# A change to a kernel

A Trainium2 kernel in Tile for eight cores. Each change is traced through the code before it is run; then its result is given, and at the end why.

## The inputs

From the reference program:

~~~python
kernel_name = 'mk_macaron_d1_jaxref_r4_767e16'
_drawn_inputs = setup_float32
def setup_float32(seed: int=0):
    np.random.seed(seed)
    _w = jnp.asarray
    def _L0_attn_setup():
        import jax, jax.numpy as jnp
        import numpy as np
        EMBED = 256
        HEADS = 16
        key = jax.random.key(0)
        ks = jax.random.split(key, 6)
        N, S = (1, 1024)
        half = EMBED // 2
        x = jax.random.normal(ks[0], (N, S, EMBED), dtype=jnp.float32)
        Wq = jax.random.normal(ks[1], (half, half), dtype=jnp.float32) * 0.02
        Wk = jax.random.normal(ks[2], (half, half), dtype=jnp.float32) * 0.02
        Wv = jax.random.normal(ks[3], (half, half), dtype=jnp.float32) * 0.02
        Wo = jax.random.normal(ks[4], (EMBED, half), dtype=jnp.float32) * 0.02
        bo = jnp.zeros((EMBED,), dtype=jnp.float32)
        return {'x': x, 'Wq': Wq, 'Wk': Wk, 'Wv': Wv, 'Wo': Wo, 'bo': bo}
    _L0_attn_in = _L0_attn_setup()
    def _L0_ffn_setup():
        import jax, jax.numpy as jnp
        import numpy as np
        B, N, D = (4, 512, 256)
        SPARSITY = 0.01
        key = jax.random.key(0)
        k1, k2, k3 = jax.random.split(key, 3)
        x = jax.random.normal(k1, (B, N, D), dtype=jnp.float32)
        spatial = jax.random.normal(k2, (D, D), dtype=jnp.float32) * 0.02
        freq = jnp.fft.fft(spatial, axis=-1)
        k = int(D * SPARSITY)
        mag = jnp.abs(freq)
        kth = jax.lax.top_k(mag, k)[0][:, -1:]
        w_sparse = jnp.where(mag >= kth, freq, 0.0 + 0j)
        bias = jax.random.normal(k3, (D,), dtype=jnp.float32) * 0.01
        return {'x': x, 'w_freq_real': jnp.real(w_sparse).astype(jnp.float32), 'w_freq_imag': jnp.imag(w_sparse).astype(jnp.float32), 'bias': bias}
    _L0_ffn_in = _L0_ffn_setup()
    _d = {'L0_attn_x': _L0_attn_in['x'], 'L0_attn_Wq': _L0_attn_in['Wq'], 'L0_attn_Wk': _L0_attn_in['Wk'], 'L0_attn_Wv': _L0_attn_in['Wv'], 'L0_attn_Wo': _L0_attn_in['Wo'], 'L0_attn_bo': _L0_attn_in['bo'], 'L0_ffn_w_freq_real': _L0_ffn_in['w_freq_real'], 'L0_ffn_w_freq_imag': _L0_ffn_in['w_freq_imag'], 'L0_ffn_bias': _L0_ffn_in['bias']}
    _x0 = _d['L0_attn_x']
    _d['L0_attn_x'] = jax.random.normal(jax.random.fold_in(jax.random.key(0), 1), (8, 512, 256), dtype=_x0.dtype)
    del _x0
    return _d
def setup_float32(seed=0):
    import zlib
    import numpy as np
    out = dict(_drawn_inputs(seed))
    spreads = {'L0_attn_bo': (0.0, 0.1)}
    factors = {'L0_attn_Wq': 8.0,
     'L0_attn_Wk': 8.0,
     'L0_attn_Wv': 8.0,
     'L0_attn_Wo': 8.0,
     'L0_ffn_bias': 6.884}
    for name, (base, spread) in spreads.items():
        noise = np.random.default_rng([zlib.crc32(name.encode()), seed]).standard_normal(out[name].shape)
        drawn = base * np.exp(spread * noise) if base else spread * noise
        out[name] = jnp.asarray(drawn.astype(out[name].dtype))
    for name, factor in factors.items():
        out[name] = (out[name] * factor).astype(out[name].dtype)
    return out
def setup_inputs():
    return {k: jnp.asarray(v).astype(jnp.bfloat16) for k, v in setup_float32(0).items()}
~~~

## The kernel

This version passes the check below.

~~~python
import numpy as np
import ml_dtypes
import concourse.bass as bass
import concourse.tile as tile
from concourse import mybir
BF = mybir.dt.bfloat16
F32 = mybir.dt.float32
ALU = mybir.AluOpType
ACTF = mybir.ActivationFunctionType
PSUM = bass.MemoryType.PSUM
S, D, HD = 512, 256, 128
EPS = 1e-5
BANK = 2048
SAFE_LO, SAFE_HI = 2.0**-90, 2.0**90
def input_shard_spec():
    return {"L0_attn_x": (("core_a", "core_b", "hbm"), None, None)}
def _dft_table():
    n = np.arange(256)
    th = 2.0 * np.pi * ((n[:, None] * n[None, :]) % 256) / 256.0
    c, s = np.cos(th), np.sin(th)
    c1 = c.copy()
    c1[0, :] = 0.0
    first = np.concatenate([c1[:128], s[:128]], axis=1)
    second = np.concatenate([c[128:], s[128:]], axis=1)
    return np.concatenate([first, second, c[:128]], axis=1).astype(ml_dtypes.bfloat16)
def _small_table():
    p = np.arange(128)
    diags = [np.diag(((p % 32) // 8 == j).astype(np.float64)) for j in range(4)]
    rows = np.zeros((128, 256))
    rows[0, :] = 0.5
    rows[1, 128:] = 1.0
    return np.concatenate([np.eye(128)] + diags + [rows], axis=1).astype(ml_dtypes.bfloat16)
def kernel(tc, ins, outs):
    nc = tc.nc
    x_in, out = ins["L0_attn_x"], outs[0]
    dft = nc.inline_tensor(_dft_table(), "dft_table")
    small = nc.inline_tensor(_small_table(), "small_table")
    head_rows = nc.inline_tensor(np.repeat(np.eye(16), 8, axis=0).astype(np.float32), "head_rows")
    groups = [list(range(8))]
    ET = mybir.EngineType
    with (
        tc.sbuf_pool(name="const", bufs=1) as cp,
        tc.sbuf_pool(name="work", bufs=1) as wp,
        tc.sbuf_pool(name="ptiles", bufs=12) as pp,
        tc.sbuf_pool(name="tail", bufs=2) as tp,
        tc.sbuf_pool(name="exact", bufs=1) as xp,
        tc.tile_pool(name="psum", bufs=1, space=PSUM) as ps,
        tc.manual_schedule(engines={ET.PE, ET.Activation, ET.DVE, ET.Pool}),
    ):
        def bank(name, b, shape, dtype=F32):
            return ps.tile(shape, dtype, name=name, offset=b * BANK)
        nc.scalar.preload_act_table_set("natural_log_exp_and_others")
        cs = cp.tile([128, 1280], BF, name="cs")
        wr = cp.tile([128, 2, D], BF, name="wr")
        wi = cp.tile([128, 2, D], BF, name="wi")
        xs = [cp.tile([128, 2, D], BF, name=f"xs{h}") for h in range(2)]
        sm = cp.tile([128, 896], BF, name="sm")
        xv = x_in[0].rearrange("(t p) d -> p t d", p=128)
        nc.sync.dma_start(out=cs[:, 0:512], in_=dft[:, 0:512])
        nc.scalar.dma_start(out=wr[:], in_=ins["L0_ffn_w_freq_real"].rearrange("(t p) o -> p t o", p=128))
        nc.sync.dma_start(out=wi[:], in_=ins["L0_ffn_w_freq_imag"].rearrange("(t p) o -> p t o", p=128))
        nc.scalar.dma_start(out=cs[:, 512:1024], in_=dft[:, 512:1024])
        nc.sync.dma_start(out=xs[0][:], in_=xv[:, 0:2, :])
        nc.scalar.dma_start(out=xs[1][:], in_=xv[:, 2:4, :])
        nc.sync.dma_start(out=sm[:], in_=small[:, :])
        nc.scalar.dma_start(out=cs[:, 1024:1280], in_=dft[:, 1024:1280])
        warm = cp.tile([128, 512], BF, name="warm")
        nc.vector.memset(warm[:], 0.0)
        rows = cp.tile([128, D], BF, name="rows")
        nc.vector.memset(rows[:], 0.0)
        wqkv = cp.tile([128, 3, HD], BF, name="wqkv")
        for i, n in enumerate(["L0_attn_Wq", "L0_attn_Wk", "L0_attn_Wv"]):
            nc.gpsimd.dma_start(out=wqkv[:, i, :], in_=ins[n][:, :])
        nc.gpsimd.dma_start(out=rows[0:1, :], in_=ins["L0_ffn_bias"][None, :])
        nc.gpsimd.dma_start(out=rows[1:2, :], in_=ins["L0_attn_bo"][None, :])
        wo = cp.tile([128, 2, HD], BF, name="wo")
        nc.sync.dma_start(out=wo[:], in_=ins["L0_attn_Wo"].rearrange("(t p) h -> p t h", p=128))
        bias_b = cp.tile([128, D], BF, name="bias_b")
        nc.sync.dma_start(out=bias_b[:], in_=ins["L0_ffn_bias"][None, :].to_broadcast((128, D)))
        bo_b = cp.tile([128, D], BF, name="bo_b")
        nc.sync.dma_start(out=bo_b[:], in_=ins["L0_attn_bo"][None, :].to_broadcast((128, D)))
        ident = sm[:, 0:128]
        diags = sm[:, 128:640]
        selectors = (sm[:, 640:768], sm[:, 768:896])
        eps_t = cp.tile([128, 1], F32, name="eps_t")
        nc.vector.memset(eps_t[:], EPS)
        nhalf = cp.tile([128, 1], F32, name="nhalf")
        nc.vector.memset(nhalf[:], -0.5)
        vm = cp.tile([128, 4, 4, HD], BF, name="vm")
        om = cp.tile([128, 4, HD], BF, name="om")
        off = cp.tile([128, 128], BF, name="off")
        off_last = cp.tile([128, 64], BF, name="off_last")
        ones = cp.tile([128, 64], BF, name="ones")
        nc.vector.memset(ones[:], 1.0)
        nc.vector.memset(vm[:], 0.0)
        nc.vector.memset(om[:], 0.0)
        for j in range(4):
            nc.vector.memset(om[:, j, :].rearrange("p (c e) -> p c e", e=32)[:, :, 8 * j : 8 * j + 8], 1.0)
        hb = cp.tile([128, D], F32, name="hb")
        z1 = [wp.tile([128, D], BF, name=f"z1_{t}") for t in range(4)]
        z1t = [wp.tile([128, 2, 256], BF, name=f"z1t{h}") for h in range(2)]
        mm_w = [wp.tile([128, D], BF, name=f"mm_w{i}") for i in range(2)]
        womat = wp.tile([128, 2 * D], BF, name="womat")
        wqm = wp.tile([128, 512], BF, name="wqm")
        wkvt = wp.tile([128, 2, HD], BF, name="wkvt")
        win = wp.tile([128, 2, D], BF, name="win")
        at = [wp.tile([128, 512], BF, name=f"at{i}") for i in range(2)]
        x1c = [wp.tile([128, D], BF, name=f"x1c{t}") for t in range(4)]
        x1ct = wp.tile([128, 2, S], BF, name="x1ct")
        z2 = [wp.tile([128, HD], BF, name=f"z2_{t}") for t in range(4)]
        z2t = [wp.tile([128, n], BF, name=f"z2t_{i}") for i, n in enumerate((128, 128, 256))]
        kt_s = [wp.tile([128, n], BF, name=f"kt_{i}") for i, n in enumerate((128, 128, 256))]
        qm = [wp.tile([128, 4, 128], BF, name=f"qm{b}") for b in range(4)]
        mv1 = [wp.tile([128, 2, 2], F32, name=f"mv1_{h}") for h in range(2)]
        rs1 = [wp.tile([128, 2], F32, name=f"rs1_{h}") for h in range(2)]
        mv2 = [wp.tile([128, 2], F32, name=f"mv2_{t}") for t in range(4)]
        rs2 = [wp.tile([128, 1], F32, name=f"rs2_{t}") for t in range(4)]
        def z2t_of(t):
            return z2t[t][:] if t < 2 else z2t[2][:, (t - 2) * 128 : (t - 1) * 128]
        def k_of(t):
            return kt_s[t][:] if t < 2 else kt_s[2][:, (t - 2) * 128 : (t - 1) * 128]
        def rstd(dst, var, on_act=True):
            if on_act:
                nc.scalar.activation(dst, var, ACTF.Ln, bias=eps_t[0 : dst.shape[0], :])
                nc.scalar.activation(dst, dst, ACTF.Exp, scale=-0.5)
            else:
                nc.gpsimd.tensor_scalar(out=dst, in0=var, scalar1=EPS, scalar2=1.0, op0=ALU.add, op1=ALU.mult)
                nc.gpsimd.tensor_tensor(out=dst, in0=dst, in1=nhalf[0 : dst.shape[0], :], op=ALU.pow)
        def stats(dst, src, name):
            st = wp.tile([128, 6], F32, name=name)
            nc.vector.bn_stats(out=st[:], in_=src)
            return lambda: nc.vector.bn_aggr(out=dst, in_=st[:])
        def xhat(t):
            h, n = divmod(t, 2)
            nc.vector.tensor_scalar(
                out=z1[t][:], in0=xs[h][:, n, :], scalar1=mv1[h][:, n, 0:1], scalar2=rs1[h][:, n : n + 1],
                op0=ALU.subtract, op1=ALU.mult,
            )
        def mm(out_, lhsT, rhs, start, stop, **kw):
            nc.tensor.matmul(out_, lhsT=lhsT, rhs=rhs, start=start, stop=stop, skip_group_check=True, **kw)
        wps = bank("wps", 7, [128, 512])
        for _ in range(5):
            mm(wps[:], warm[:, 0:128], warm[:], True, True)
        nc.vector.tensor_scalar(out=win[:], in0=wi[:], scalar1=-1.0, scalar2=None, op0=ALU.mult)
        pa = [bank(f"pa{i}", i, [128, 512]) for i in range(2)]
        for kt in range(2):
            c0 = 512 * kt
            for ot in range(2):
                mm(pa[ot][:], wr[:, kt, ot * 128 : ot * 128 + 128], cs[:, c0 : c0 + 512], kt == 0, False)
            for ot in range(2):
                osl = slice(ot * 128, ot * 128 + 128)
                mm(pa[ot][:, 0:256], wi[:, kt, osl], cs[:, c0 + 256 : c0 + 512], False, kt == 1)
                mm(pa[ot][:, 256:512], win[:, kt, osl], cs[:, c0 : c0 + 256], False, kt == 1)
        ag = [stats(mv1[0][:, n, :], xs[0][:, n, :], f"st1_{n}") for n in range(2)]
        ag[0]()
        ag[1]()
        rstd(rs1[0][:], mv1[0][:, :, 1])
        ag2 = stats(mv1[1][:, 0, :], xs[1][:, 0, :], "st1_2")
        nc.scalar.copy(out=at[0][:], in_=pa[0][:])
        nc.scalar.copy(out=at[1][:], in_=pa[1][:])
        xhat(0)
        xhat(1)
        ag3 = stats(mv1[1][:, 1, :], xs[1][:, 1, :], "st1_3")
        ag2()
        ag3()
        pwq = bank("pwq", 2, [128, 512])
        mm(pwq[:], wqkv[:, 0, :], diags, True, True)
        x1t = [bank("x1_0", 6, [128, D]), bank("x1_1", 7, [128, D])]
        x1 = [x1t[0][:], x1t[1][:]]
        def x1_pre(t, dst, with_bo, start, q0=0, qn=128):
            h, n = divmod(t, 2)
            mm(dst, ident[:, q0 : q0 + qn], xs[h][:, n, :], start, False)
            mm(dst, selectors[with_bo][:, 0:qn], rows[:], False, False)
        def x1_main(t, dst, stop, q0=0, qn=128):
            h, n = divmod(t, 2)
            for dt in range(2):
                mm(dst, z1t[h][:, dt, n * 128 + q0 : n * 128 + q0 + qn], mm_w[dt][:], False, stop and dt == 1)
        def heat(n, b, name):
            ph = bank(name, b, [128, 512])
            for _ in range(n):
                mm(ph[:], warm[:, 0:128], warm[:], True, True)
        def z1_transpose(h):
            pt = bank(f"pt{h}", 3, [128, 4, 128], BF)
            for n in range(2):
                for dt in range(2):
                    nc.tensor.transpose(pt[:, 2 * dt + n, :], z1[2 * h + n][:, dt * 128 : dt * 128 + 128], ident)
            return z1t[h][:], pt[:].rearrange("p (d n) f -> p d (n f)", d=2)
        o_, i_ = z1_transpose(0)
        nc.scalar.copy(out=o_, in_=i_)
        rstd(rs1[1][:], mv1[1][:, :, 1])
        pm = [bank(f"pm{i}", 4 + i, [128, D]) for i in range(2)]
        for n, (ot, ri) in enumerate([(0, 1), (0, 0), (1, 1), (1, 0)]):
            for jt in range(2):
                lo = ri * 256 + jt * 128
                if ri == 1:
                    rhs = cs[:, 512 * ot + 256 : 512 * ot + 512]
                else:
                    rhs = cs[:, 1024:1280] if ot == 0 else cs[:, 512:768]
                mm(pm[jt][:], at[ot][:, lo : lo + 128], rhs, n == 0, n == 3)
        nc.scalar.mul(out=mm_w[0][:], in_=pm[0][:], mul=0.5 / 256)
        nc.vector.tensor_scalar(out=mm_w[1][:], in0=pm[1][:], scalar1=0.5 / 256, scalar2=None, op0=ALU.mult)
        pw = bank("pw", 0, [128, 256], BF)
        for i in range(2):
            nc.tensor.transpose(pw[:, i * 128 : i * 128 + 128], wqkv[:, 1 + i, :], ident)
        for t in range(2):
            x1_pre(t, x1[t], False, True)
        nc.scalar.copy(out=wqm[:], in_=pwq[:])
        nc.scalar.copy(out=wkvt[:], in_=pw[:].rearrange("p (a b) -> p a b", a=2))
        xhat(2)
        xhat(3)
        for t in range(2):
            x1_main(t, x1[t], True)
        x1t.append(bank("x1_23", 4, [128, 2, D]))
        x1 += [x1t[2][:, 0, :], x1t[2][:, 1, :]]
        o_, i_ = z1_transpose(1)
        for t in (2, 3):
            x1_pre(t, x1[t], False, t == 2)
        def ln2_stats(t):
            return stats(mv2[t][:], x1[t], f"st2_{t}")
        def z2_of(t):
            nc.vector.tensor_scalar(
                out=z2[t][:], in0=x1[t][:, 0:HD], scalar1=mv2[t][:, 0:1], scalar2=rs2[t][:],
                op0=ALU.subtract, op1=ALU.mult,
            )
        def centred(t):
            nc.vector.scalar_tensor_tensor(
                out=x1c[t][:], in0=x1[t], scalar=mv2[t][:, 0:1], in1=bo_b[:], op0=ALU.subtract, op1=ALU.add
            )
        ln2_stats(0)()
        rstd(rs2[0][:], mv2[0][:, 1:2])
        ag = ln2_stats(1)
        nc.vector.tensor_copy(out=o_, in_=i_)
        ag()
        rstd(rs2[1][:], mv2[1][:, 1:2])
        heat(1, 1, "ph0")
        z2_of(0)
        z2_of(1)
        def z2_transpose(b, tiles):
            pz = bank(f"pz{tiles[0]}", b, [128, len(tiles), 128], BF)
            for n, t in enumerate(tiles):
                nc.tensor.transpose(pz[:, n, :], z2[t][:], ident)
            return pz
        pz = z2_transpose(0, [0])
        nc.scalar.copy(out=z2t[0][:], in_=pz[:, 0, :])
        for t in (2, 3):
            x1_main(t, x1[t], True)
        pz1 = z2_transpose(5, [1])
        ln2_stats(2)()
        rstd(rs2[2][:], mv2[2][:, 1:2], False)
        pq = [bank(f"pq0_{i}", 1 + i, [128, 2, 128]) for i in range(2)]
        pk = bank("pk0", 3, [128, 128])
        for i in range(2):
            for j in range(2):
                jj = 2 * i + j
                mm(pq[i][:, j, :], wqm[:, jj * 128 : jj * 128 + 128], z2t[0][:], j == 0, True)
            if i == 0:
                mm(pk[:], wkvt[:, 0, :], z2t[0][:], True, True)
        nc.vector.tensor_copy(out=qm[0][:, 0:2, :], in_=pq[0][:])
        nc.scalar.copy(out=kt_s[0][:], in_=pk[:])
        nc.scalar.copy(out=qm[0][:, 2:4, :], in_=pq[1][:])
        heat(2, 0, "ph1")
        nc.vector.tensor_copy(out=z2t[1][:], in_=pz1[:, 0, :])
        ln2_stats(3)()
        rstd(rs2[3][:], mv2[3][:, 1:2], False)
        blocks = [(0, 128), (128, 128), (256, 128), (384, 64), (448, 64)]
        units = []
        for b, (q0, qn) in enumerate(blocks):
            kn = 128 // qn
            units += [(b, list(range(k, k + kn)), ip) for k in range(0, 4, kn) for ip in range(2)]
        slots = [0, 1, 0, 1] + [(2, 0, 1)[i % 3] for i in range(len(units))]
        pts = {}
        def emit_e(u):
            if u >= len(units):
                return
            b, kts, ip = units[u]
            q0, qn = blocks[b]
            e = bank(f"e{u}", 2 * slots[u], [128, 2, 512])
            for n, kt in enumerate(kts):
                for a in range(2):
                    rsl = slice(32 * (2 * ip + a), 32 * (2 * ip + a) + 32)
                    mm(
                        e[:, a, n * 4 * qn : (n + 1) * 4 * qn].rearrange("p (j q) -> p j q", j=4), k_of(kt)[rsl, :],
                        qm[q0 // 128][rsl, :, q0 % 128 : q0 % 128 + qn], n == 0, True,
                    )
            p = pp.tile([128, 2, 512], BF, name="p", tag="p")
            pieces = len(kts) if u == len(units) - 1 else 1
            for c in range(pieces):
                csl = slice(c * 512 // pieces, (c + 1) * 512 // pieces)
                nc.scalar.activation(p[:, :, csl], e[:, :, csl], ACTF.Exp, scale=0.25)
            pts[u] = p
        def emit_av(us, od):
            for n, kt in enumerate(units[us[0]][1]):
                for j in range(4):
                    for kind in range(2):
                        for u in us:
                            b, _, ip = units[u]
                            qn = blocks[b][1]
                            for a in range(2):
                                csl = slice(32 * (2 * ip + a), 32 * (2 * ip + a) + 32)
                                lhsT = vm[:, j, kt, csl] if kind == 0 else om[:, j, csl]
                                lo = (n * 4 + j) * qn
                                mm(
                                    od[csl, kind, 0:qn], lhsT, pts[u][:, a, lo : lo + qn],
                                    kt == 0 and j == 0 and kind == 0, True, tile_position=(0, csl.start),
                                )
        emit_e(0)
        emit_e(1)
        pk = bank("pk1", 5, [128, 128])
        mm(pk[:], wkvt[:, 0, :], z2t[1][:], True, True)
        nc.vector.tensor_copy(out=kt_s[1][:], in_=pk[:])
        z2_of(2)
        centred(0)
        heat(2, 5, "ph2")
        z2_of(3)
        emit_e(2)
        pz = z2_transpose(5, [2, 3])
        centred(2)
        nc.vector.tensor_copy(out=z2t[2][:], in_=pz[:].rearrange("p a b -> p (a b)"))
        od = bank("od0", 6, [128, 2, 128])
        def busy(od, n, start=False):
            for _ in range(n):
                mm(od[:].rearrange("p a b -> p (a b)"), warm[:, 0:128], warm[:, 0:256], start, True)
        busy(od, 2, True)
        emit_e(3)
        pk = bank("pk23", 5, [128, 256])
        mm(pk[:], wkvt[:, 0, :], z2t[2][:], True, True)
        centred(3)
        nc.vector.tensor_copy(out=kt_s[2][:], in_=pk[:])
        busy(od, 2)
        def values(b):
            pv = bank("pv", b, [128, 4, HD])
            for t in range(4):
                mm(pv[:, t, :], z2t_of(t), wkvt[:, 1, :], t == 0, True)
            for j in range(4):
                nc.vector.tensor_copy(
                    out=vm[:, j, :, :].rearrange("p t (c e) -> p (t c) e", e=32)[:, :, 8 * j : 8 * j + 8],
                    in_=pv[:].rearrange("p t (c e) -> p (t c) e", e=32)[:, :, 8 * j : 8 * j + 8],
                )
        def queries(b, bk):
            pq_ = bank(f"pq{b}", bk, [128, 4, 128])
            for j in range(4):
                mm(pq_[:, j, :], wqm[:, j * 128 : j * 128 + 128], z2t_of(b), j == 0, True)
            nc.vector.tensor_copy(out=qm[b][:], in_=pq_[:])
        centred(1)
        emit_e(4)
        values(7)
        busy(od, 2)
        def wo_m():
            pwm = bank("pwm", 7, [128, 2 * D])
            for et in range(2):
                mm(pwm[:, et * 128 : et * 128 + 128], wo[:, et, :], ident, et == 0, True)
            for et in range(2):
                mm(pwm[:, D:], wo[:, et, :], mm_w[et][:], False, et == 1)
            nc.vector.tensor_copy(out=womat[:], in_=pwm[:])
        def x1c_transpose(dt):
            pc = bank(f"pc{dt}", 7, [128, S], BF)
            for t in range(4):
                nc.tensor.transpose(pc[:, t * 128 : t * 128 + 128], x1c[t][:, dt * 128 : dt * 128 + 128], ident)
            nc.vector.tensor_copy(out=x1ct[:, dt, :], in_=pc[:])
        last = len(blocks) - 1
        def norm(b, od, between=None):
            qn = blocks[b][1]
            src_d, src_o = od[:, 1, 0:qn], od[:, 0, 0:qn]
            if b < last:
                ods = tp.tile([128, 2, qn], F32, name="ods", tag=f"ods{qn}")
                nc.vector.tensor_copy(out=ods[:], in_=od[:, :, 0:qn])
                src_d, src_o = ods[:, 1, :], ods[:, 0, :]
                if between:
                    between()
            rd = tp.tile([128, qn], F32, name="rd", tag=f"rd{qn}")
            nc.vector.reciprocal(out=rd[:], in_=src_d)
            att = tp.tile([128, qn], BF, name="att", tag=f"att{qn}")
            nc.vector.tensor_mul(out=att[:], in0=src_o, in1=rd[:])
            clamped = tp.tile([128, qn], F32, name="clamped", tag=f"clamped{qn}")
            nc.gpsimd.tensor_scalar(
                out=clamped[:], in0=rd[:], scalar1=SAFE_LO, scalar2=SAFE_HI, op0=ALU.max, op1=ALU.min
            )
            to = off_last[:] if b == last else off[:, 0:qn] if b == 0 else clamped[:]
            nc.gpsimd.tensor_tensor(out=to, in0=rd[:], in1=clamped[:], op=ALU.subtract)
            if 0 < b < last:
                nc.gpsimd.tensor_tensor(out=off[:, 0:qn], in0=off[:, 0:qn], in1=clamped[:], op=ALU.add)
            if b == last and between:
                between()
            return b, att
        pxs = {}
        def finish_pre(b, bk):
            q0, qn = blocks[b]
            t, o = divmod(q0, 128)
            if b == last:
                px = [bank(f"px{b}_{i}", bk + i, [128, D])[0:qn, :] for i in range(2)]
            else:
                both = bank(f"px{b}", bk, [128, 2, D])
                px = [both[0:qn, i, :] for i in range(2)]
            x1_pre(t, px[0], True, True, o, qn)
            x1_main(t, px[0], False, o, qn)
            for dt in range(2):
                mm(px[1], x1ct[:, dt, q0 : q0 + qn], mm_w[dt][:], b == last and dt == 0, False)
            pxs[b] = px
        def finish_a(b, att):
            qn = blocks[b][1]
            px = pxs[b]
            for i in range(2):
                mm(px[i], att[:], womat[:, i * D : (i + 1) * D], False, True)
            st3 = tp.tile([128, 6], F32, name="st3", tag="st3")
            mv3 = tp.tile([128, 2], F32, name="mv3", tag="mv3")
            rs3 = tp.tile([128, 1], F32, name="rs3", tag="rs3")
            x2h = tp.tile([128, D], F32, name="x2h", tag="x2h")
            nc.vector.bn_stats(out=st3[0:qn, :], in_=px[0])
            nc.vector.bn_aggr(out=mv3[0:qn, :], in_=st3[0:qn, :])
            rstd(rs3[0:qn, :], mv3[0:qn, 1:2], b == last)
            nc.vector.tensor_add(out=x2h[0:qn, :], in0=px[0], in1=hb[0:qn, :])
            return b, rs3, x2h
        def exchange(src, dst, repeat="R p f -> S p R f"):
            with tc.collective(replica_groups=groups, shared_outs=[dst[:]], sems=1) as cc:
                (recv,) = cc.sems
                inc = cc.remote_dma_broadcast_einops(dst[:], src[:], remote_sem=recv, repeat=repeat)
                cc.wait_inc(recv, inc, acquire=[dst[:]])
        evs = {}
        def finish_b(b, rs3, x2h):
            q0, qn = blocks[b]
            px = pxs.pop(b)
            w = D + 2 * (b == last)
            ob = wp.tile([qn, w], BF, name=f"ob{b}")
            if b == last:
                pf = bank("pf", 2, [128, 192])
                junk = wp.tile([qn, 192], BF, name="junk")
                mm(pf[0:qn, 0:128], ones[:, 0:qn], off[:], True, True)
                mm(pf[0:qn, 128:192], ones[:, 0:qn], off_last[:], False, True)
                nc.scalar.activation(
                    junk[:], pf[0:qn, :], ACTF.Identity, accum_out=ob[:, D:w].bitcast(F32)
                )
            nc.vector.scalar_tensor_tensor(
                out=ob[:, 0:D], in0=px[1], scalar=rs3[0:qn, :], in1=x2h[0:qn, :], op0=ALU.mult, op1=ALU.add
            )
            ev = wp.tile([qn, 8, w], BF, name=f"ev{b}")
            exchange(ob, ev)
            nc.sync.dma_start(out=out[:, q0 : q0 + qn, :].rearrange("r p d -> p r d"), in_=ev[:, :, 0:D])
            evs[b] = ev
        def exact():
            hm = xp.tile([128, 16], F32, name="hm")
            xob = xp.tile([128, 4, D], BF, name="xob")
            xev = xp.tile([128, 8, 4, D], BF, name="xev")
            nc.sync.dma_start(out=hm[:], in_=head_rows[:, :])
            qa = xp.tile([128, 4, 128], BF, name="qa")
            ka = xp.tile([128, S], BF, name="ka")
            va = xp.tile([128, 4, HD], BF, name="va")
            acc = xp.tile([128, 4, 128], F32, name="acc")
            qh = xp.tile([128, 4, 128], BF, name="qh")
            for i, (k0, kn) in enumerate(((0, 128), (128, 128), (256, 256))):
                nc.scalar.copy(out=ka[:, k0 : k0 + kn], in_=kt_s[i][:])
            nc.gpsimd.memset(acc[:], 0.0)
            nc.gpsimd.tensor_tensor(out=va[:], in0=vm[:, 0, :, :], in1=vm[:, 1, :, :], op=ALU.add)
            for j in (2, 3):
                nc.gpsimd.tensor_tensor(out=va[:], in0=va[:], in1=vm[:, j, :, :], op=ALU.add)
            for b in range(4):
                nc.gpsimd.tensor_tensor(out=qa[:, b, :], in0=qm[b][:, 0, :], in1=qm[b][:, 1, :], op=ALU.add)
                for j in (2, 3):
                    nc.gpsimd.tensor_tensor(out=qa[:, b, :], in0=qa[:, b, :], in1=qm[b][:, j, :], op=ALU.add)
            with tc.For_i(0, 16) as h:
                rows_h = hm[:, bass.ds(h, 1)]
                nc.vector.tensor_scalar(out=qh[:], in0=qa[:], scalar1=rows_h, scalar2=None, op0=ALU.mult)
                for b in range(4):
                    e = bank(f"xe{b}", b % 2, [128, S])
                    mm(e[:], qh[:, b, :], ka[:], True, True)
                    top = xp.tile([128, 1], F32, name=f"top{b}")
                    den = xp.tile([128, 1], F32, name=f"den{b}")
                    pe = xp.tile([128, S], F32, name=f"pe{b}")
                    pn = xp.tile([128, S], BF, name=f"pn{b}")
                    pnt = xp.tile([128, 4, 128], BF, name=f"pnt{b}")
                    nc.vector.tensor_reduce(out=top[:], in_=e[:], op=ALU.max, axis=mybir.AxisListType.X)
                    nc.vector.tensor_scalar(out=top[:], in0=top[:], scalar1=-0.25, scalar2=None, op0=ALU.mult)
                    nc.scalar.activation(pe[:], e[:], ACTF.Exp, bias=top[:], scale=0.25, accum_out=den[:])
                    nc.vector.reciprocal(out=den[:], in_=den[:])
                    nc.vector.tensor_scalar(out=pn[:], in0=pe[:], scalar1=den[:], scalar2=None, op0=ALU.mult)
                    pt_ = bank(f"xt{b}", 2 + b % 2, [128, 4, 128], BF)
                    for kt in range(4):
                        nc.tensor.transpose(pt_[:, kt, :], pn[:, kt * 128 : kt * 128 + 128], ident)
                    nc.vector.tensor_copy(out=pnt[:], in_=pt_[:])
                    po = bank(f"xo{b}", 4 + b % 2, [128, 128])
                    for kt in range(4):
                        mm(po[:], va[:, kt, :], pnt[:, kt, :], kt == 0, kt == 3)
                    nc.vector.scalar_tensor_tensor(
                        out=acc[:, b, :], in0=po[:], scalar=rows_h, in1=acc[:, b, :], op0=ALU.mult, op1=ALU.add
                    )
            for b in range(4):
                att = xp.tile([128, 128], BF, name=f"xatt{b}")
                nc.vector.tensor_copy(out=att[:], in_=acc[:, b, :])
                px = bank(f"xpx{b}", 7, [128, 2, D])
                x1_pre(b, px[:, 0, :], True, True)
                x1_main(b, px[:, 0, :], False)
                for dt in range(2):
                    mm(px[:, 1, :], x1ct[:, dt, b * 128 : b * 128 + 128], mm_w[dt][:], False, False)
                for i in range(2):
                    mm(px[:, i, :], att[:], womat[:, i * D : (i + 1) * D], False, True)
                st = xp.tile([128, 6], F32, name=f"xst{b}")
                mv = xp.tile([128, 2], F32, name=f"xmv{b}")
                rs = xp.tile([128, 1], F32, name=f"xrs{b}")
                x2h = xp.tile([128, D], F32, name=f"xx2h{b}")
                nc.vector.bn_stats(out=st[:], in_=px[:, 0, :])
                nc.vector.bn_aggr(out=mv[:], in_=st[:])
                rstd(rs[:], mv[:, 1:2])
                nc.vector.tensor_add(out=x2h[:], in0=px[:, 0, :], in1=hb[:])
                nc.vector.scalar_tensor_tensor(
                    out=xob[:, b, :], in0=px[:, 1, :], scalar=rs[:], in1=x2h[:], op0=ALU.mult, op1=ALU.add
                )
            exchange(xob, xev, "R p b f -> S p R b f")
            for b in range(4):
                nc.sync.dma_start(
                    out=out[:, b * 128 : b * 128 + 128, :].rearrange("r p d -> p r d"), in_=xev[:, :, b, :]
                )
        half = pend = None
        for n in range(16):
            us = (2 * n, 2 * n + 1)
            b = units[2 * n][0]
            if n and units[2 * n - 1][0] != b:
                od = bank(f"od{b}", 6, [128, 2, 128])
            for u in {0: (5, 6), 1: (7, 8), 2: (), 3: (10,)}.get(n, (2 * n + 3, 2 * n + 4)):
                if u < 31:
                    emit_e(u)
            if n < 15:
                emit_av(us, od)
            if n == 0:
                queries(1, 7)
                nc.gpsimd.tensor_scalar(out=hb[:], in0=bias_b[:], scalar1=0.5, scalar2=0.0, op0=ALU.mult, op1=ALU.add)
            elif n == 1:
                wo_m()
            elif n == 2:
                emit_e(9)
                x1c_transpose(0)
            elif n == 3:
                x1c_transpose(1)
            elif n in (4, 5):
                queries(n - 2, 7)
            if n < 2:
                busy(od, 1)
            if n in (7, 10):
                finish_b(*half)
            if n in (3, 7, 11):
                pend = norm(b, od)
            elif n == 13:
                emit_e(31)
                pend = norm(b, od, lambda: finish_b(*half))
            if n in (6, 8, 11, 14):
                finish_pre((6, 8, 11, 14).index(n), 7)
            if n in (6, 9, 12, 14):
                half = finish_a(*pend)
            if n == 15:
                emit_av(us[0:1], od)
                finish_pre(4, 0)
                emit_av(us[1:2], od)
                pend = norm(b, od, lambda: finish_b(*half))
        finish_b(*finish_a(*pend))
        flag = wp.tile([1, 1], F32, name="flag")
        nc.vector.tensor_reduce(
            out=flag[:], in_=evs[last][0:1, :, D : D + 2].bitcast(F32), op=ALU.add, axis=mybir.AxisListType.XY
        )
        unsafe = nc.values_load(
            flag[:].bitcast(mybir.dt.int32), skip_runtime_bounds_check_because="only compared with zero"
        )
        with tc.If(unsafe != 0, preferred_fallthrough_block=False):
            exact()
~~~

## The check

Each version is built for the chip and then run in the instruction-level simulator with its race detector on. The run must end, and the outputs must be finite and agree with the reference within bounds. A version can fail by a data race, a semaphore race, a deadlock, NaN or inf, wrong values, a read of memory that it has not written, or a refusal by the build. The simulator fills memory that was never written with NaN and refuses most reads of bytes that still belong to an earlier tile. Tile gives a tile its slot at its first write; tiles of one tag take their slots in the order in which the code first writes them, while other ready work may be reordered; a deadlock over slots is found when the kernel is built.

## Change 1, to the kernel above

~~~diff
--- before.py
+++ after.py
@@ -88,14 +88,13 @@
         nc.vector.memset(nhalf[:], -0.5)
         vm = cp.tile([128, 4, 4, HD], BF, name="vm")
         om = cp.tile([128, 4, HD], BF, name="om")
-        off = cp.tile([128, 128], BF, name="off")
-        off_last = cp.tile([128, 64], BF, name="off_last")
+        off = cp.tile([128, 5, 16], BF, name="off")
         ones = cp.tile([128, 64], BF, name="ones")
+        nc.vector.memset(off[:], 0.0)
         nc.vector.memset(ones[:], 1.0)
-        nc.vector.memset(vm[:], 0.0)
-        nc.vector.memset(om[:], 0.0)
-        for j in range(4):
-            nc.vector.memset(om[:, j, :].rearrange("p (c e) -> p c e", e=32)[:, :, 8 * j : 8 * j + 8], 1.0)
+        va = [cp.tile([128, 2, 16, 9], BF, name=f"va{i}") for i in range(2)]
+        for i in range(2):
+            nc.vector.memset(va[i][:], 1.0)
         hb = cp.tile([128, D], F32, name="hb")
         z1 = [wp.tile([128, D], BF, name=f"z1_{t}") for t in range(4)]
         z1t = [wp.tile([128, 2, 256], BF, name=f"z1t{h}") for h in range(2)]
@@ -288,21 +287,21 @@
                 csl = slice(c * 512 // pieces, (c + 1) * 512 // pieces)
                 nc.scalar.activation(p[:, :, csl], e[:, :, csl], ACTF.Exp, scale=0.25)
             pts[u] = p
-        def emit_av(us, od):
-            for n, kt in enumerate(units[us[0]][1]):
-                for j in range(4):
-                    for kind in range(2):
-                        for u in us:
-                            b, _, ip = units[u]
-                            qn = blocks[b][1]
-                            for a in range(2):
-                                csl = slice(32 * (2 * ip + a), 32 * (2 * ip + a) + 32)
-                                lhsT = vm[:, j, kt, csl] if kind == 0 else om[:, j, csl]
-                                lo = (n * 4 + j) * qn
-                                mm(
-                                    od[csl, kind, 0:qn], lhsT, pts[u][:, a, lo : lo + qn],
-                                    kt == 0 and j == 0 and kind == 0, True, tile_position=(0, csl.start),
-                                )
+        def emit_av(u, od, pieces=None):
+            b, kts, ip = units[u]
+            qn = blocks[b][1]
+            first = u == 0 or units[u - 1][0] != b
+            for n, kt in enumerate(kts):
+                if pieces is not None and n not in pieces:
+                    continue
+                for a in range(2):
+                    for j in range(4):
+                        h = 4 * (2 * ip + a) + j
+                        lo = (n * 4 + j) * qn
+                        mm(
+                            od[0:qn, 9 * h : 9 * h + 9], pts[u][:, a, lo : lo + qn], va[kt // 2][:, kt % 2, h, :],
+                            first and n == 0 and a == 0 and j == 0, True,
+                        )
         emit_e(0)
         emit_e(1)
         pk = bank("pk1", 5, [128, 128])
@@ -316,10 +315,10 @@
         pz = z2_transpose(5, [2, 3])
         centred(2)
         nc.vector.tensor_copy(out=z2t[2][:], in_=pz[:].rearrange("p a b -> p (a b)"))
-        od = bank("od0", 6, [128, 2, 128])
+        od = bank("od0", 6, [128, 512])
         def busy(od, n, start=False):
             for _ in range(n):
-                mm(od[:].rearrange("p a b -> p (a b)"), warm[:, 0:128], warm[:, 0:256], start, True)
+                mm(od[:, 256:512], warm[:, 0:128], warm[:, 0:256], start, True)
         busy(od, 2, True)
         emit_e(3)
         pk = bank("pk23", 5, [128, 256])
@@ -331,10 +330,9 @@
             pv = bank("pv", b, [128, 4, HD])
             for t in range(4):
                 mm(pv[:, t, :], z2t_of(t), wkvt[:, 1, :], t == 0, True)
-            for j in range(4):
+            for i in range(2):
                 nc.vector.tensor_copy(
-                    out=vm[:, j, :, :].rearrange("p t (c e) -> p (t c) e", e=32)[:, :, 8 * j : 8 * j + 8],
-                    in_=pv[:].rearrange("p t (c e) -> p (t c) e", e=32)[:, :, 8 * j : 8 * j + 8],
+                    out=va[i][:, :, :, 0:8], in_=pv[:, 2 * i : 2 * i + 2, :].rearrange("p t (h e) -> p t h e", e=8)
                 )
         def queries(b, bk):
             pq_ = bank(f"pq{b}", bk, [128, 4, 128])
@@ -358,30 +356,28 @@
                 nc.tensor.transpose(pc[:, t * 128 : t * 128 + 128], x1c[t][:, dt * 128 : dt * 128 + 128], ident)
             nc.vector.tensor_copy(out=x1ct[:, dt, :], in_=pc[:])
         last = len(blocks) - 1
-        def norm(b, od, between=None):
+        def norm(b, od):
             qn = blocks[b][1]
-            src_d, src_o = od[:, 1, 0:qn], od[:, 0, 0:qn]
-            if b < last:
-                ods = tp.tile([128, 2, qn], F32, name="ods", tag=f"ods{qn}")
-                nc.vector.tensor_copy(out=ods[:], in_=od[:, :, 0:qn])
-                src_d, src_o = ods[:, 1, :], ods[:, 0, :]
-                if between:
-                    between()
-            rd = tp.tile([128, qn], F32, name="rd", tag=f"rd{qn}")
-            nc.vector.reciprocal(out=rd[:], in_=src_d)
-            att = tp.tile([128, qn], BF, name="att", tag=f"att{qn}")
-            nc.vector.tensor_mul(out=att[:], in0=src_o, in1=rd[:])
-            clamped = tp.tile([128, qn], F32, name="clamped", tag=f"clamped{qn}")
+            o9 = od[0:qn, 0:144].rearrange("p (h e) -> p h e", e=9)
+            rd = tp.tile([128, 16], F32, name="rd", tag="rd")
+            nc.vector.reciprocal(out=rd[0:qn, :], in_=o9[:, :, 8])
+            att = tp.tile([128, 16, 8], BF, name="att", tag="att")
+            nc.vector.tensor_tensor(
+                out=att[0:qn], in0=o9[:, :, 0:8], in1=rd[0:qn, :].unsqueeze(2).to_broadcast((qn, 16, 8)), op=ALU.mult
+            )
+            inside = tp.tile([128, 16], F32, name="inside", tag="inside")
             nc.gpsimd.tensor_scalar(
-                out=clamped[:], in0=rd[:], scalar1=SAFE_LO, scalar2=SAFE_HI, op0=ALU.max, op1=ALU.min
+                out=inside[0:qn, :], in0=rd[0:qn, :], scalar1=SAFE_LO, scalar2=SAFE_HI, op0=ALU.max, op1=ALU.min
             )
-            to = off_last[:] if b == last else off[:, 0:qn] if b == 0 else clamped[:]
-            nc.gpsimd.tensor_tensor(out=to, in0=rd[:], in1=clamped[:], op=ALU.subtract)
-            if 0 < b < last:
-                nc.gpsimd.tensor_tensor(out=off[:, 0:qn], in0=off[:, 0:qn], in1=clamped[:], op=ALU.add)
-            if b == last and between:
-                between()
-            return b, att
+            nc.gpsimd.tensor_tensor(out=off[0:qn, b, :], in0=rd[0:qn, :], in1=inside[0:qn, :], op=ALU.subtract)
+            return att
+        def att_t(b, att, bk):
+            qn = blocks[b][1]
+            pat = bank(f"pat{b}", bk, [128, 128], BF)
+            nc.tensor.transpose(pat[:, 0:qn], att[0:qn].rearrange("p h e -> p (h e)"), ident[0:qn, 0:qn])
+            atts = tp.tile([128, 128], BF, name="atts", tag="atts")
+            nc.vector.tensor_copy(out=atts[:, 0:qn], in_=pat[:, 0:qn])
+            return atts
         pxs = {}
         def finish_pre(b, bk):
             q0, qn = blocks[b]
@@ -396,11 +392,11 @@
             for dt in range(2):
                 mm(px[1], x1ct[:, dt, q0 : q0 + qn], mm_w[dt][:], b == last and dt == 0, False)
             pxs[b] = px
-        def finish_a(b, att):
+        def finish_a(b, atts):
             qn = blocks[b][1]
             px = pxs[b]
             for i in range(2):
-                mm(px[i], att[:], womat[:, i * D : (i + 1) * D], False, True)
+                mm(px[i], atts[:, 0:qn], womat[:, i * D : (i + 1) * D], False, True)
             st3 = tp.tile([128, 6], F32, name="st3", tag="st3")
             mv3 = tp.tile([128, 2], F32, name="mv3", tag="mv3")
             rs3 = tp.tile([128, 1], F32, name="rs3", tag="rs3")
@@ -415,27 +411,26 @@
                 (recv,) = cc.sems
                 inc = cc.remote_dma_broadcast_einops(dst[:], src[:], remote_sem=recv, repeat=repeat)
                 cc.wait_inc(recv, inc, acquire=[dst[:]])
-        evs = {}
+        evs = [wp.tile([qn, 8, D + 2 * (b == last)], BF, name=f"ev{b}") for b, (_, qn) in enumerate(blocks)]
         def finish_b(b, rs3, x2h):
             q0, qn = blocks[b]
             px = pxs.pop(b)
             w = D + 2 * (b == last)
             ob = wp.tile([qn, w], BF, name=f"ob{b}")
             if b == last:
-                pf = bank("pf", 2, [128, 192])
-                junk = wp.tile([qn, 192], BF, name="junk")
-                mm(pf[0:qn, 0:128], ones[:, 0:qn], off[:], True, True)
-                mm(pf[0:qn, 128:192], ones[:, 0:qn], off_last[:], False, True)
+                pf = bank("pf", 3, [128, 80])
+                junk = wp.tile([qn, 80], BF, name="junk")
+                mm(pf[0:qn, :], ones[:, 0:qn], off[:].rearrange("p b h -> p (b h)"), True, True)
                 nc.scalar.activation(
                     junk[:], pf[0:qn, :], ACTF.Identity, accum_out=ob[:, D:w].bitcast(F32)
                 )
             nc.vector.scalar_tensor_tensor(
                 out=ob[:, 0:D], in0=px[1], scalar=rs3[0:qn, :], in1=x2h[0:qn, :], op0=ALU.mult, op1=ALU.add
             )
-            ev = wp.tile([qn, 8, w], BF, name=f"ev{b}")
-            exchange(ob, ev)
+            ev = evs[b]
+            inc = cc.remote_dma_broadcast_einops(ev[:], ob[:], remote_sem=cc.sems[b], repeat="R p f -> S p R f")
+            cc.wait_inc(cc.sems[b], inc, acquire=[ev[:]])
             nc.sync.dma_start(out=out[:, q0 : q0 + qn, :].rearrange("r p d -> p r d"), in_=ev[:, :, 0:D])
-            evs[b] = ev
         def exact():
             hm = xp.tile([128, 16], F32, name="hm")
             xob = xp.tile([128, 4, D], BF, name="xob")
@@ -443,15 +438,16 @@
             nc.sync.dma_start(out=hm[:], in_=head_rows[:, :])
             qa = xp.tile([128, 4, 128], BF, name="qa")
             ka = xp.tile([128, S], BF, name="ka")
-            va = xp.tile([128, 4, HD], BF, name="va")
+            vx = xp.tile([128, 4, HD], BF, name="vx")
             acc = xp.tile([128, 4, 128], F32, name="acc")
             qh = xp.tile([128, 4, 128], BF, name="qh")
             for i, (k0, kn) in enumerate(((0, 128), (128, 128), (256, 256))):
                 nc.scalar.copy(out=ka[:, k0 : k0 + kn], in_=kt_s[i][:])
             nc.gpsimd.memset(acc[:], 0.0)
-            nc.gpsimd.tensor_tensor(out=va[:], in0=vm[:, 0, :, :], in1=vm[:, 1, :, :], op=ALU.add)
-            for j in (2, 3):
-                nc.gpsimd.tensor_tensor(out=va[:], in0=va[:], in1=vm[:, j, :, :], op=ALU.add)
+            for i in range(2):
+                nc.gpsimd.tensor_copy(
+                    out=vx[:, 2 * i : 2 * i + 2, :].rearrange("p t (h e) -> p t h e", e=8), in_=va[i][:, :, :, 0:8]
+                )
             for b in range(4):
                 nc.gpsimd.tensor_tensor(out=qa[:, b, :], in0=qm[b][:, 0, :], in1=qm[b][:, 1, :], op=ALU.add)
                 for j in (2, 3):
@@ -478,7 +474,7 @@
                     nc.vector.tensor_copy(out=pnt[:], in_=pt_[:])
                     po = bank(f"xo{b}", 4 + b % 2, [128, 128])
                     for kt in range(4):
-                        mm(po[:], va[:, kt, :], pnt[:, kt, :], kt == 0, kt == 3)
+                        mm(po[:], vx[:, kt, :], pnt[:, kt, :], kt == 0, kt == 3)
                     nc.vector.scalar_tensor_tensor(
                         out=acc[:, b, :], in0=po[:], scalar=rows_h, in1=acc[:, b, :], op0=ALU.mult, op1=ALU.add
                     )
@@ -508,48 +504,46 @@
                 nc.sync.dma_start(
                     out=out[:, b * 128 : b * 128 + 128, :].rearrange("r p d -> p r d"), in_=xev[:, :, b, :]
                 )
-        half = pend = None
-        for n in range(16):
-            us = (2 * n, 2 * n + 1)
-            b = units[2 * n][0]
-            if n and units[2 * n - 1][0] != b:
-                od = bank(f"od{b}", 6, [128, 2, 128])
-            for u in {0: (5, 6), 1: (7, 8), 2: (), 3: (10,)}.get(n, (2 * n + 3, 2 * n + 4)):
-                if u < 31:
-                    emit_e(u)
-            if n < 15:
-                emit_av(us, od)
-            if n == 0:
-                queries(1, 7)
-                nc.gpsimd.tensor_scalar(out=hb[:], in0=bias_b[:], scalar1=0.5, scalar2=0.0, op0=ALU.mult, op1=ALU.add)
-            elif n == 1:
-                wo_m()
-            elif n == 2:
-                emit_e(9)
-                x1c_transpose(0)
-            elif n == 3:
-                x1c_transpose(1)
-            elif n in (4, 5):
-                queries(n - 2, 7)
-            if n < 2:
-                busy(od, 1)
-            if n in (7, 10):
-                finish_b(*half)
-            if n in (3, 7, 11):
-                pend = norm(b, od)
-            elif n == 13:
-                emit_e(31)
-                pend = norm(b, od, lambda: finish_b(*half))
-            if n in (6, 8, 11, 14):
-                finish_pre((6, 8, 11, 14).index(n), 7)
-            if n in (6, 9, 12, 14):
-                half = finish_a(*pend)
-            if n == 15:
-                emit_av(us[0:1], od)
-                finish_pre(4, 0)
-                emit_av(us[1:2], od)
-                pend = norm(b, od, lambda: finish_b(*half))
-        finish_b(*finish_a(*pend))
+        steps = {
+            1: lambda: queries(1, 7), 3: wo_m, 5: lambda: x1c_transpose(0), 7: lambda: x1c_transpose(1),
+            10: lambda: queries(2, 7), 14: lambda: queries(3, 7),
+        }
+        nc.gpsimd.tensor_scalar(out=hb[:], in0=bias_b[:], scalar1=0.5, scalar2=0.0, op0=ALU.mult, op1=ALU.add)
+        att, atts, half = {}, {}, {}
+        with tc.collective(replica_groups=groups, shared_outs=[ev[:] for ev in evs], sems=len(evs)) as cc:
+            for u in range(32):
+                b = units[u][0]
+                if u and units[u - 1][0] != b:
+                    od = bank(f"od{b}", 6, [128, 512])
+                if u >= 2:
+                    emit_e(u + 3)
+                if u == 31:
+                    emit_av(u, od, [0])
+                    half[3] = finish_a(3, atts[3])
+                    emit_av(u, od, [1])
+                    att[4] = norm(4, od)
+                    finish_b(*half[3])
+                    break
+                emit_av(u, od)
+                if u < 30:
+                    busy(od, 2)
+                if u in steps:
+                    steps[u]()
+                if u in (7, 15, 23, 27):
+                    att[b] = norm(b, od)
+                for c, (t0, t1, t2) in enumerate(((9, 11, 13), (17, 18, 20), (24, 25, 27), (28, 30, 0))):
+                    if u == t0:
+                        atts[c] = att_t(c, att[c], 7)
+                    if u == t1:
+                        finish_pre(c, 7)
+                        if c < 3:
+                            half[c] = finish_a(c, atts[c])
+                    if u == t2 and c < 3:
+                        finish_b(*half[c])
+                if u == 30:
+                    finish_pre(4, 0)
+            atts[4] = att_t(4, att[4], 2)
+            finish_b(*finish_a(4, atts[4]))
         flag = wp.tile([1, 1], F32, name="flag")
         nc.vector.tensor_reduce(
             out=flag[:], in_=evs[last][0:1, :, D : D + 2].bitcast(F32), op=ALU.add, axis=mybir.AxisListType.XY
~~~

### Trace

1. Hunks in order.
 - Constants: `off` becomes `[128,5,16]` with a memset. `vm` and `om` give way to `va[0..1]`, each `[128,2,16,9]`, memset to 1.0.
 - `emit_av`: probabilities become the stationary operand and `va` the moving one; output is `od[0:qn, 9h:9h+9]` in bank 6.
 - `od0` is `[128,512]`; `busy` writes columns 256:512.
 - `values`: two copies into `va[i][:,:,:,0:8]`.
 - `norm`: 16 denominators per query; tags `rd`, `att`, `inside`. New `att_t` transposes into bank 7 or 2; tag `atts`.
 - `finish_a` takes `atts`. `evs` is a list built up front. `pf` moves to bank 3 with 80 columns. Exchanges use `cc.sems[b]` of one collective.
 - `exact`: `vx` copied from `va`.
 - Main loop: 32 single-unit steps inside the collective.

2. Does the head index match the value layout? `h = 4 * (2 * ip + a) + j`, and the old column was 32·(2ip+a)+8j = 8h. `pv[...].rearrange("p t (h e) -> p t h e", e=8)` puts channel 8h+e at head h. Column 8 is never overwritten after `memset(va[i][:], 1.0)`, so it gives the sum of the probabilities. Both tiles are fully written before unit 0, since `values(7)` precedes the loop. The moving slice is nine contiguous bf16 at byte offset 18h of its key tile's part, element-aligned as the Trainium skill's SBUF page requires.

3. Units: blocks 0 to 2 give eight each (0–7, 8–15, 16–23), and blocks 3 and 4 four each (24–27, 28–31). For unit 24, `kts=[0,1]`, qn=64, `lo=(n*4+j)*64`, which matches how `e` was laid out. For unit 31, `pieces` [0] then [1] cover both key tiles once.

4. Written bits in bank 6. `first` is true for units 0, 8, 16, 24, 28, so one start matmul per block clears the whole bank over the quadrants written. Heads 1 to 15 then find clear bits and overwrite; later key tiles add. With qn=128 that covers four quadrants, and `busy` after it (start False) overwrites columns 256:512 with zero. No group's partial sum is cleared midway.

5. With qn=64 the start covers quadrants 0 and 1 only, as the Trainium skill's PSUM page states. `busy(od, 2)` at units 24 to 29 has M=128, so quadrants 2 and 3 at columns 256:512 keep set bits from block 2's `busy`. Does that add onto od2's bytes through od3? Yes: 0 is added to the 0 that od2's `busy` left, since `warm` is zero. The result is finite, and `norm` reads only `od[0:qn, 0:144]`, so no value depends on it. The remaining exposure is whether the simulator counts such an accumulate as a read of an earlier tile's bytes; the printed lines do not settle that. No operand read names those bytes.

6. Bank 7 schedule: `values` before the loop; queries(1) at u=1, `wo_m` 3, transposes 5 and 7, `pat0` 9, queries(2) 10, `px0` 11 to 13, queries(3) 14, `pat1` 17, `px1` 18–20, `pat2` 24, `px2` 25–27, `pat3` 28, `px3` 30–31. Each tile's last read is emitted before the next write. `qm[1]` is first read by unit 8 (emitted at u=5), `qm[2]` by unit 16 (u=13), `qm[3]` by unit 24 (u=21); all come after their queries.

7. Tail banks. Slots: unit 29 has (2,0,1)[25%3]=0, so banks 0 and 1; unit 30 slot 1, banks 2 and 3; unit 31 slot 2, banks 4 and 5. `finish_pre(4, 0)` at u=30 takes banks 0 and 1 after exp 29. `pat4` takes bank 2 and `pf` bank 3, both after exp 30. No overlap with e31. All live at distinct banks from od4 and px3.

8. Normalisation. `reciprocal` reads PSUM column 8 of each head into `rd[0:qn]`; the multiply has one PSUM tensor and one SBUF tensor, which the one-PSUM-input rule allows. `att_t` transposes `[qn,128]` to `[128,qn]` with `ident[0:qn,0:qn]`; the output channel is 8h+e, the row order of `womat`. Pool touches only `rd`, `inside`, `off`, all SBUF. The od tile's release makes the next block's start wait for both Vector reads, so no bank collision there.

9. Flag path. `off` is zeroed, then block b writes `off[0:qn, b, :]`; partitions 64:128 for blocks 3 and 4 stay zero. `pf` reads all 80 columns, after `norm(4)`. `accum_out` fills `ob[:, D:w]`, and the other columns come from the Vector instruction, so ob4 is whole before it is sent.

10. Tags with two buffers. `atts[3]` is made at u=28, read at 31, and `atts[4]` follows; `x2h` of block 3 is read by `finish_b` before block 4's. `att`, `rd`, `inside` are each consumed before a third allocation. At most five `p` tiles are ahead, against 12.

11. Collective. `finish_b` finds `cc` as the enclosing function's name, bound by the `with`. Each block has its own `cc.sems[b]`, one increment set and one wait, so no increment of one exchange can meet another's wait. Every core broadcasts before it waits, in the same block order, so no cycle forms. `acquire=[ev[:]]` precedes the output DMA. The five `ev` tiles are distinct and not reused, so one entry for all of them lets no peer overwrite live bytes. The flag reads `evs[last]` after the block.

12. Order at u=31: av piece 0, `finish_a(3)` (atts from 28, px3 from 30), av piece 1, `norm(4)`, `finish_b(3)`. Vector waits on tensor work and on Pool's `rstd`, which precedes `norm(4)`'s Pool operations. No circular wait. `hb` is written before its first use in `finish_a(0)`.

13. `exact`: `vx` is filled from `va` for both halves before the loop; `vm` is no longer read or written anywhere.

14. Weighing: index, bank, slot and semaphore checks all close. The riskiest new access is the 128-row `busy` over a 64-row block, closed in value by `warm` being zero and by `norm` reading only `od[0:qn, 0:144]`. If it were refused it would be as a stale read. A pass is the likelier forecast, with moderate confidence.

Verdict before the run: it passes the check (chance of passing: 60 in 100).

### Result

The version read memory that it had not written, or went out of bounds.

~~~text
concourse.bass_interp.WorkerFailure: Worker process crashed during simulation: 4 (exit code 1), 6 (exit code 1), 8 (exit code 1)
Worker 4 raised RuntimeError: Attempt to read data for psum tensor od3_878 (id: 65) accessed memory that's potentially conflicting with
- od2_717 (line 51, id: 54)
(The other workers' errors are in this exception's `raised`, and on stderr.)
~~~

## Trying a fix

Step 5 found this fault: od3_878 is the tile of block 3, whose qn is 64, od2_717 the bank's previous owner, and the 128-row `busy` accumulates onto the latter's set bits in partitions 64 to 127. Limiting `busy` to the block's qn rows keeps it inside what the start cleared.

~~~diff
--- before.py
+++ after.py
@@ -317,7 +317,7 @@
         nc.vector.tensor_copy(out=z2t[2][:], in_=pz[:].rearrange("p a b -> p (a b)"))
         od = bank("od0", 6, [128, 512])
-        def busy(od, n, start=False):
+        def busy(od, n, start=False, qn=128):
             for _ in range(n):
-                mm(od[:, 256:512], warm[:, 0:128], warm[:, 0:256], start, True)
+                mm(od[0:qn, 256:512], warm[:, 0:qn], warm[:, 0:256], start, True)
         busy(od, 2, True)
         emit_e(3)
@@ -527,5 +527,5 @@
                 emit_av(u, od)
                 if u < 30:
-                    busy(od, 2)
+                    busy(od, 2, qn=blocks[b][1])
                 if u in steps:
                     steps[u]()
~~~

Units 24 and 28 start with 64 rows and clear the bank in quadrants 0 and 1; `busy` at units 24 to 29 now writes only there, into clear columns or its own zeros. No new tile or space is needed. The stop came at od3, so a fault in block 4, its tail banks, the five-semaphore collective or the flag path may still be hidden; those checks closed in the trace, which favours a pass. Chance of passing: 82 in 100.

The patched version passed the check.

The run confirms that `busy` limited to `blocks[b][1]` output rows removes the refusal, and that block 4's tail, the five-semaphore collective and the flag path pass the same check; the patched version was not run on a chip. The patch cures the fault and adds no order. It keeps every filler matmul and gives up only their output rows 64 to 127 in blocks 3 and 4.

## Why change 1 failed

The rule is from the Trainium skill's PSUM page: a start clears written-bits over the whole bank, but only in the 32-partition quadrants that it writes, and a matmul without one adds where the bit is set. Before the change, `busy` ran only in block 0, after its own 128-row start, and every block's `emit_av` started all four quadrants.

On a chip that page has the same add happen. Here zero is added to the zero `od2`'s `busy` left, and `norm` reads only `od[0:qn, 0:144]`, so no output would change. The refusal is the simulator's.

The trace in hindsight. Step 5 found the exact access and then let it go: "whether the simulator counts such an accumulate as a read of an earlier tile's bytes; the printed lines do not settle that." They pointed to a refusal: the check says that it "refuses most reads of bytes that still belong to an earlier tile", and an add onto a set bit takes the old value as an operand. "No operand read names those bytes" overlooked the accumulator as an input, and step 14 then treated a harmless value as closure.

Step 4 holds as written: its four-quadrant clause speaks of qn=128 only, and step 5 took up qn=64. Steps 7, 9, 10 and 11, on the tail banks, the flag, the tags and the collective, concern lines that the patch left alone, and the patched version passed with them.

To carry over. When a filler or accumulating matmul without a start shares a bank with a start matmul of fewer output partitions, check that, in the quadrants that start left uncleared, it writes no column whose bit an earlier tile left set; a zero addend does not make the read of an earlier tile's bytes acceptable to the simulator.
